# A change to a kernel

A Trainium2 kernel in raw Bass for eight cores. Each change is traced through the code before it is run; then its result is given, and at the end why.

## The inputs

From the reference program:

~~~python
kernel_name = 'mk_seq_preln_d1_jaxref_1024_e58395'
def setup_inputs(seed: int = 0):
    np.random.seed(seed)
    _w = jnp.asarray
    def _L0_attn_setup():
        import jax, jax.numpy as jnp
        import numpy as np
        DIM = 1024
        HEADS = 16
        key = jax.random.key(seed)
        k1, k2, k3, k4 = jax.random.split(key, 4)
        x = jax.random.normal(k1, (4, 4096, DIM), dtype=jnp.float32)
        W_qkv = jax.random.normal(k2, (3 * DIM, DIM), dtype=jnp.float32) * (1.0 / np.sqrt(DIM))
        W_proj = jax.random.normal(k3, (DIM, DIM), dtype=jnp.float32) * (1.0 / np.sqrt(DIM))
        b_proj = jax.random.normal(k4, (DIM,), dtype=jnp.float32) * 0.01
        return {'x': x, 'W_qkv': W_qkv, 'W_proj': W_proj, 'b_proj': b_proj}
    _L0_attn_in = _L0_attn_setup()
    def _L0_ffn_setup():
        import jax, jax.numpy as jnp
        import numpy as np
        B, S, D, O, E, K = (4, 2048, 1024, 1024, 8, 2)
        key = jax.random.key(seed)
        ks = jax.random.split(key, 5)
        scale_in = 1.0 / np.sqrt(D)
        x = jax.random.normal(ks[0], (B, S, D), dtype=jnp.float32)
        gate_w = jax.random.uniform(ks[1], (E, D), jnp.float32, -scale_in, scale_in)
        gate_b = jax.random.uniform(ks[2], (E,), jnp.float32, -scale_in, scale_in)
        expert_w = jax.random.uniform(ks[3], (E, D, O), jnp.float32, -scale_in, scale_in)
        expert_b = jax.random.uniform(ks[4], (E, O), jnp.float32, -scale_in, scale_in)
        return {'x': x, 'gate_w': gate_w, 'gate_b': gate_b, 'expert_w': expert_w, 'expert_b': expert_b}
    _L0_ffn_in = _L0_ffn_setup()
    _d = {
        "L0_attn_x": _L0_attn_in["x"],
        "L0_attn_W_qkv": _L0_attn_in["W_qkv"],
        "L0_attn_W_proj": _L0_attn_in["W_proj"],
        "L0_attn_b_proj": _L0_attn_in["b_proj"],
        "L0_ffn_gate_w": _L0_ffn_in["gate_w"],
        "L0_ffn_gate_b": _L0_ffn_in["gate_b"],
        "L0_ffn_expert_w": _L0_ffn_in["expert_w"],
        "L0_ffn_expert_b": _L0_ffn_in["expert_b"],
    }
    _x0 = _d["L0_attn_x"]
    _d["L0_attn_x"] = jax.random.normal(jax.random.fold_in(jax.random.key(seed), 1), (32, 2048, 1024), dtype=_x0.dtype)
    del _x0
    return _d
~~~

## The kernel

This version passes the check below. Parts that the changes do not touch are left out, as marked.

~~~python
import numpy as np
import concourse.bass as bass
import concourse.mybir as mybir
F32 = mybir.dt.float32
BF16 = mybir.dt.bfloat16
I32 = mybir.dt.int32
U8 = mybir.dt.uint8
AF = mybir.ActivationFunctionType
ALU = mybir.AluOpType
AX = mybir.AxisListType
SBUF_BYTES = 229376
SBUF_BASE = 16384 + 512
B, S, D, H, E, O = 4, 2048, 1024, 16, 8, 1024
N = B * S
DT, NT, NCH, TPC, CH = D // 128, S // 128, 4, 4, 512
NPAIR = H // 2
TT = B * NT
NC = TT // TPC
EPS, ZEPS = 1e-5, 1e-6
J = (N + E * 127) // 128
BLK = N // 128
TROWS = 2 * (E + 1) * BLK
SPARE = 2 * E * 128
NX1, NX2, NN2, NXG, NZ = 3, 5, 2, 6, 9
WE = DT * O * 2
BIG = 8388608.0
def build():
    nc = bass.Bass("TRN2", target_bir_lowering=False,
                   dynamic_dma_scratch_size=16384)
    def dram(name, shape, dt, kind):
        return nc.dram_tensor(name, shape, dt, kind=kind).ap()
# ... lines 32 to 44 left out
    ln2s = dram("ln2s", [N, D], BF16, "Internal")
# ... lines 46 to 49 left out
    cur = [SBUF_BASE]
    def at(name, shape, dt, offset):
        return nc.alloc_sbuf_tensor_at(name, shape, dt, offset=offset).ap()
    def bump(name, shape, dt, nbytes):
        a = at(name, shape, dt, cur[0])
        cur[0] = (cur[0] + nbytes + 31) & ~31
        return a
# ... lines 57 to 67 left out
    kvT = bump("kvT", [128, D], BF16, 2048)
    assert cur[0] >= a0 + E * WE
    m_at = cur[0]
    mt = bump("mt", [128, NPAIR * D], BF16, WE)
    q_at = cur[0]
    q_s = [bump(f"q{i}", [128, DT * CH], BF16, 8192) for i in range(2)]
    x2_at = cur[0]
    x2 = [bump(f"x2_{i}", [128, D], F32, 4096) for i in range(NX2)]
    n2_at = cur[0]
    nrm2 = [bump(f"nrm2_{i}", [128, D], BF16, 2048) for i in range(NN2)]
    l2T = [bump(f"l2T{i}", [128, D], BF16, 2048) for i in range(2)]
    r_s = [bump(f"r{i}", [128, 512], F32, 2048) for i in range(2)]
    bp_bc = bump("bp_bc", [128, D], F32, 4096)
    s_at = cur[0]
    sq = [bump(f"sq{i}", [128, 512], F32, 2048) for i in range(2)]
    ks = bump("ks", [128, D], BF16, 2048)
    cb = bump("cb_s", [128, 512], BF16, 1024)
    cf = bump("cf_s", [128, 500], F32, 2000)
# ... lines 86 to 92 left out
    st2 = bump("st2", [128, 4 * 12], F32, 192)
    mv2 = bump("mv2", [128, 4 * 2], F32, 32)
    rs2 = bump("rs2", [128, 4], F32, 16)
    lg = bump("lg", [128, 32], F32, 128)
    ga = bump("ga", [128, 32], F32, 128)
    gm = bump("gm", [128, 16], F32, 64)
    ed = bump("ed", [128, 4], F32, 16)
    oh = [bump(f"oh{i}", [128, 64], BF16, 128) for i in range(2)]
    pre = [bump(f"pre{i}", [128, 64], BF16, 128) for i in range(2)]
    rt = bump("rt", [128, 64], F32, 256)
    rowf = bump("rowf", [128, 8], F32, 32)
    ridx = [bump(f"ridx{i}", [128, 8], I32, 32) for i in range(2)]
    ent = [bump(f"ent{i}", [128, 16], F32, 64) for i in range(2)]
    cnt = bump("cnt", [128, 16], F32, 64)
    cum = bump("cum", [128, 16], F32, 64)
    gj = bump("gj", [128, 8], F32, 32)
    ecol = bump("ecol", [128, 2], BF16, 4)
    gidx = bump("gidx", [128, 2], I32, 8)
    assert cur[0] <= SBUF_BYTES, cur[0]
    stage = [at(f"stage{i}", [128, DT * 512], F32, o)
             for i, o in enumerate((wp_at, m_at, q_at, x2_at))]
    wall = at("wall", [128, E * WE], U8, a0)
    we = [wall[:, e * WE:(e + 1) * WE].bitcast(BF16) for e in range(E)]
    eb8 = at("eb8", [128, E * O * 2], U8, m_at)
    ebb = eb8.bitcast(BF16)
    z = [at(f"z{i}", [128, D], F32, x2_at + i * 4096 if i < NX2 else q_at + (i - NX2) * 4096)
         for i in range(NZ)]
    xg = [at(f"xg{i}", [128, D], BF16, n2_at + i * 2048) for i in range(NXG)]
    xT = [at(f"xT{i}", [128, D], BF16, n2_at + (NXG + i) * 2048) for i in range(2)]
    assert n2_at + (NXG + 2) * 2048 <= s_at
    tabg = [at(f"tabg{k}", [J, 256], F32, s_at + k * 1024) for k in range(2)]
    idxt = at("idxt", [128, 2 * J], I32, s_at + 2048)
    scr = at("scr", [128, 2 * J], F32, s_at + 2048 + 576)
    woff = at("woff", [1, 2 * J], I32, s_at + 4096)
    boff = at("boff", [1, 2 * J], I32, s_at + 4096 + 576)
    erow = at("erow", [1, 2 * J], F32, s_at + 4096 + 1152)
    ident, upper, ones, diag = (cb[:, i * 128:(i + 1) * 128] for i in range(4))
    base_c, tie_c, tok_c = cf[:, 0:64], cf[:, 64:72], cf[:, 72:136]
    j_c, kj_c, tri_c = cf[:, 136:137], cf[:, 137:139], cf[:, 139:203]
    identf = cf[:, 203:203 + 128]
    pk = [nc.alloc_psum_tensor(f"pk{i}", [128, 512], F32).ap() for i in range(8)]
    p6b, p7b = pk[6].bitcast(BF16), pk[7].bitcast(BF16)
    sem = nc.alloc_semaphore
    d_cb, d_cf, d_stg = sem("d_cb"), sem("d_cf"), [sem(f"d_stg{i}") for i in range(8)]
    d_x1 = [sem(f"d_x1_{i}") for i in range(NX1)]
    d_x2 = [sem(f"d_x2_{i}") for i in range(NX2)]
    d_st = [sem(f"d_st{i}") for i in range(NX2)]
    d_ln = [sem(f"d_ln{i}") for i in range(NN2)]
    d_pre, d_we, d_eb = sem("d_pre"), sem("d_we"), sem("d_eb")
    d_w, d_gw, d_cast, d_ecast = sem("d_w"), sem("d_gw"), sem("d_cast"), sem("d_ecast")
    d_sc = [sem("d_sc0"), sem("d_sc1")]
    d_tg = sem("d_tg")
    d_xg = [sem(f"d_xg{i}") for i in range(NXG)]
    d_o = [sem(f"d_o{i}") for i in range(NZ)]
    p_t1, p_kv, p_out, p_q = sem("p_t1"), sem("p_kv"), sem("p_out"), sem("p_q")
    p_d, p_kt, p_45, p_t2 = sem("p_d"), sem("p_kt"), sem("p_45"), sem("p_t2")
    p_g, p_rk, p_cnt, p_er = sem("p_g"), sem("p_rk"), sem("p_cnt"), sem("p_er")
    p_tab, p_tb, p_e = sem("p_tab"), sem("p_tb"), sem("p_e")
    v_seq, v_ini, v_wkv = sem("v_seq"), sem("v_ini"), sem("v_wkv")
    v_s1, v_n1, v_t1, v_ve = sem("v_s1"), sem("v_n1"), sem("v_t1"), sem("v_ve")
    v_kz, v_kvb, v_ks, v_kvt = sem("v_kz"), sem("v_kvb"), sem("v_ks"), sem("v_kvt")
    v_mul, v_45, v_s2, v_n2 = sem("v_mul"), sem("v_45"), sem("v_s2"), sem("v_n2")
    v_lg, v_ed, v_oh, v_rk, v_ent = sem("v_lg"), sem("v_ed"), sem("v_oh"), sem("v_rk"), sem("v_ent")
    v_gi, v_off, v_tab, v_eb, v_o = sem("v_gi"), sem("v_off"), sem("v_tab"), sem("v_eb"), sem("v_o")
    a_seq, a_r1, a_sq, a_kx = sem("a_seq"), sem("a_r1"), sem("a_sq"), sem("a_kx")
    a_qx, a_ln, a_r, a_t2 = sem("a_qx"), sem("a_ln"), sem("a_r"), sem("a_t2")
    a_r2, a_ed, a_tb = sem("a_r2"), sem("a_ed"), sem("a_tb")
    g_bp, g_xg = sem("g_bp"), sem("g_xg")
    order01 = [("kv", u, fc) for fc in range(4) for u in range(3)]
    order7 = [("n1", 0), ("n1", 1), ("n1", 2), ("n1", 3)]
    def order_p(v):
        if v > 0:
            order7.append(("n2", v - 1))
    for b in range(B):
        for t in range(NT):
            u = b * NT + t
            if u >= 3:
                order01 += [("kv", u, fc) for fc in range(4)]
                if t < NT - 1:
                    order7.append(("n1", u + 1))
            if b > 0 and t < TPC:
                order_p((b - 1) * NT + 12 + t)
        order01 += [("q", b * 32 + f) for f in range(DT)]
# ... lines 176 to 196 left out
    def pos_m(b, p, oc):
        return b * 48 + p * 2 + oc
    def pos_pj(v, oc):
        return (v // NT) * 48 + 16 + (v % NT) * 2 + oc
    def sync_program(eng):
        def load_x1(u):
            if u >= NX1:
                eng.wait_ge(v_n1, u - NX1 + 1)
            eng.dma_start(x1[u % NX1], x_d[u * 128:(u + 1) * 128, :]).then_inc(d_x1[u % NX1], 16)
        def load_x2(v):
            if v >= NX2:
                eng.wait_ge(d_st[v % NX2], 16 * (v // NX2))
            eng.dma_start(x2[v % NX2], x_d[v * 128:(v + 1) * 128, :]).then_inc(d_x2[v % NX2], 16)
        def store(v):
            eng.wait_ge(v_n2, v + 1)
            eng.dma_start(out_d[v * 128:(v + 1) * 128, :], x2[v % NX2]).then_inc(d_st[v % NX2], 16)
            eng.dma_start(ln2s[v * 128:(v + 1) * 128, :], nrm2[v % NN2]).then_inc(d_ln[v % NN2], 16)
        def p_step(v):
            if v > 0:
                store(v - 1)
            if v + 3 < TT:
                load_x2(v + 3)
        load_x1(0)
# ... lines 220 to 232 left out
        for b in range(B):
            for t in range(NT):
                u = b * NT + t
                if 3 <= u and u + 4 < TT:
                    load_x1(u + 4)
                if u == 8:
                    eng.dma_start(tabr, pad_d).then_inc(d_pre, 16)
                if b > 0 and t < TPC:
                    p_step((b - 1) * NT + 12 + t)
            for ch in range(NCH - 1):
                for m in range(TPC):
                    p_step(b * NT + ch * TPC + m)
        for m in range(TPC):
            p_step(TT - TPC + m)
        store(TT - 1)
        eng.wait_ge(p_45, 48 * B)
        eng.wait_ge(d_ecast, 16)
        eng.wait_ge(v_tab, 1)
        eng.dma_start(ebb, scr_eb.partition_broadcast(128)).then_inc(d_eb, 16)
    def gpsimd_program(eng):
        def add_bias(v):
            eng.wait_ge(d_x2[v % NX2], 16 * (v // NX2 + 1))
            eng.tensor_tensor(x2[v % NX2], x2[v % NX2], bp_bc, op=ALU.add).then_inc(g_bp, 1)
        def scatter(v):
            c, m = v // TPC, v % TPC
            eng.wait_ge(v_ent, c + 1)
            if v == 0:
                eng.wait_ge(d_pre, 16)
            for i in range(2 * m, 2 * m + 2):
                eng.indirect_dma_start(
                    tab, bass.IndirectOffsetOnAxis(ap=ridx[c % 2][:, i:i + 1], axis=0),
                    ent[c % 2][:, 2 * i:2 * i + 2], None).then_inc(d_sc[c % 2], 16)
        def p_step(v):
            if v + 2 < TT:
                add_bias(v + 2)
            if v >= 9:
                scatter(v - 9 if v < TT - 1 else v - 8)
            if v == TT - 2:
                scatter(v - 8)
            if v % 4 == 1 and v // 4 < E:
                e = v // 4
                for i in range(4):
                    eng.dma_start(
                        scr_we[e][i].rearrange("p (t n) -> p t n", t=4),
                        ew_d[e].rearrange("(t p) n -> p t n", p=128)[
                            :, i % 2 * 4:i % 2 * 4 + 4, i // 2 * 512:(i // 2 + 1) * 512]).then_inc(d_cast, 16)
# ... lines 279 to 295 left out
                for m in range(TPC):
                    p_step(b * NT + ch * TPC + m)
        for m in range(TPC):
            p_step(TT - TPC + m)
        for v in range(TT - 8, TT):
            scatter(v)
        eng.wait_ge(v_mul, 8 * NC)
        for i in range(4, NXG):
            eng.memset(xg[i], 0.0).then_inc(g_xg, 1)
        eng.wait_ge(d_sc[0], 16 * 8 * NC // 2)
        eng.wait_ge(d_sc[1], 16 * 8 * NC // 2)
        eng.wait_ge(v_gi, 1)
        for k in range(2):
            eng.indirect_dma_start(
                tabg[k], None, tabr,
                bass.IndirectOffsetOnAxis(ap=gidx[0:J, k:k + 1], axis=0)).then_inc(d_tg, 16)
        for i in range(NX2):
            eng.wait_ge(d_st[i], 16 * ((TT - 1 - i) // NX2 + 1))
        for i in range(NN2):
            eng.wait_ge(d_ln[i], 16 * ((TT - 1 - i) // NN2 + 1))
        eng.wait_ge(p_t2, TT)
        eng.wait_ge(g_xg, NXG - 4)
        eng.wait_ge(v_tab, 1)
        bound = eng.to_reg(N - 1)
        def gather_x(j):
            if j >= NXG:
                eng.wait_ge(p_tb, j - NXG + 1)
            eng.indirect_dma_start(
                xg[j % NXG], None, ln2s,
                bass.IndirectOffsetOnAxis(ap=idxt[:, j:j + 1], axis=0),
                bounds_check=bound, oob_is_err=False).then_inc(d_xg[j % NXG], 16)
        def put(j):
            eng.wait_ge(v_o, j + 1)
            eng.indirect_dma_start(
                out_d, bass.IndirectOffsetOnAxis(ap=idxt[:, j:j + 1], axis=0),
                z[j % NZ], None, compute_op=ALU.add).then_inc(d_o[j % NZ], 16)
        for j in range(2 * J):
            gather_x(j)
            if j - 5 == J:
                for i in range(NZ):
                    eng.wait_ge(d_o[i], 16 * ((J - 1 - i) // NZ + 1))
            if j >= 5:
                put(j - 5)
        for j in range(2 * J - 5, 2 * J):
# ... lines 340 to 342 left out
    def tensor_program(eng):
        def free01(x):
            i = pos01[x]
            if i >= 2:
                y = order01[i - 2]
                if y in ve_no:
                    eng.wait_ge(v_ve, ve_no[y])
                else:
                    eng.wait_ge(a_sq, sq_no[y])
            return pk[i % 2]
        def free7(x):
            i = pos7[x]
            if i > 0:
                kind, n = order7[i - 1]
                eng.wait_ge({"n1": v_t1, "n2": a_t2, "kv": v_kvt}[kind], n + 1)
        def tr1(u):
            eng.wait_ge(v_n1, u + 1)
            free7(("n1", u))
            for dt in range(DT):
                inst = eng.transpose(p7b[:, dt * 128:(dt + 1) * 128],
                                     nrm1[u % 2][:, dt * 128:(dt + 1) * 128], ident)
            inst.then_inc(p_t1, 1)
# ... lines 365 to 376 left out
        def outer(u):
            eng.wait_ge(a_kx, max(kx_no["kv", u, 0], kx_no["kv", u, 1]))
            eng.wait_ge(v_ve, max(ve_no["kv", u, 2], ve_no["kv", u, 3]))
            eng.wait_ge(v_kz, u // NT + 1)
            for h in range(H):
                p = h // 2
                inst = eng.matmul(
                    pk[2 + p // 4][(h % 2) * 64:(h % 2) * 64 + 64, (p % 4) * 65:(p % 4) * 65 + 65],
                    kt[u % 3][:, h * 64:(h + 1) * 64], vt[u % 3][:, h * 65:(h + 1) * 65],
                    start=False, stop=(u % NT == NT - 1), skip_group_check=True)
            inst.then_inc(p_out, 1)
        def q(i):
            f, ch = i % 8, (i // 8) % 4
            if i == 0:
                eng.wait_ge(d_w, 32)
            bank = free01(("q", i))
            for dt in range(DT):
                inst = eng.matmul(
                    bank, wq[:, dt * D + f * 128:dt * D + (f + 1) * 128],
                    lnx[ch][:, dt * CH:(dt + 1) * CH],
                    start=(dt == 0), stop=(dt == DT - 1))
            inst.then_inc(p_q, 1)
        def den(i):
            f, n = i % 8, i // 8
            eng.wait_ge(a_qx, i + 1)
            eng.wait_ge(v_ks, n // 4 + 1)
            if i >= 2:
                eng.wait_ge(a_ln, i - 1)
            eng.matmul(pk[2 + i % 2], ks[:, f * 128:(f + 1) * 128],
                       q_s[n % 2][:, f * CH:(f + 1) * CH],
                       start=True, stop=True).then_inc(p_d, 1)
        def kv_transpose(b):
            eng.wait_ge(v_kvb, b + 1)
            free7(("kv", b))
            for p in range(NPAIR):
                inst = eng.transpose(p7b[:, p * 128:(p + 1) * 128],
                                     kvbd[:, p * 128:(p + 1) * 128], ident)
            inst.then_inc(p_kt, 1)
        def m_pair(b, p):
            eng.wait_ge(v_kvt, b + 1)
            for oc in range(2):
                i = pos_m(b, p, oc)
                if i >= 2:
                    eng.wait_ge(v_45, i - 1)
                eng.matmul(pk[4 + oc], kvT[:, p * 128:(p + 1) * 128],
                           wp[:, p * D + oc * 512:p * D + (oc + 1) * 512],
                           start=True, stop=True).then_inc(p_45, 1)
        def proj(v):
            n, m = v // 4, v % 4
            for part in (range(DT - 1), range(DT - 1, DT)):
                eng.wait_ge(v_mul, n * 8 + part[-1] + 1)
                for oc in range(2):
                    if part[0] == 0:
                        eng.wait_ge(v_45, pos_pj(v, oc) - 1)
                    for ct in part:
                        inst = eng.matmul(
                            pk[4 + oc], q_s[n % 2][:, ct * CH + m * 128:ct * CH + (m + 1) * 128],
                            mt[:, ct * D + oc * 512:ct * D + (oc + 1) * 512],
                            start=(ct == 0), stop=(ct == DT - 1))
                    if part[0] > 0:
                        inst.then_inc(p_45, 1)
        def tr2(v):
            eng.wait_ge(v_n2, v + 1)
            free7(("n2", v))
            for dt in range(DT):
                inst = eng.transpose(p7b[:, dt * 128:(dt + 1) * 128],
                                     nrm2[v % NN2][:, dt * 128:(dt + 1) * 128], ident)
            inst.then_inc(p_t2, 1)
        def gate(v):
            m = v % 4
            eng.wait_ge(a_t2, v + 1)
            if v == 0:
                eng.wait_ge(d_gw, 16)
            if m == 0 and v > 0:
                eng.wait_ge(v_lg, v // 4)
            if m == 3 and v > 4:
                eng.wait_ge(v_rk, v // 4)
            for dt in range(DT):
                inst = eng.matmul(pk[6][:, m * E:(m + 1) * E],
                                  l2T[v % 2][:, dt * 128:(dt + 1) * 128],
                                  gw[:, dt * E:(dt + 1) * E],
                                  start=(dt == 0), stop=(dt == DT - 1))
            inst.then_inc(p_g, 1)
        def rank(c):
            eng.wait_ge(v_oh, c + 1)
            eng.matmul(pk[6][:, 64:128], upper, oh[c % 2], start=True, stop=False)
            eng.matmul(pk[6][:, 64:128], ones, pre[c % 2], start=False, stop=True).then_inc(p_rk, 1)
        def p_step(v):
            proj(v)
            if v > 0:
                tr2(v - 1)
            if v >= 2 and v <= TT - 4:
                gate(v - 2)
            if v >= 8 and v % 4 == 0:
                rank((v - 8) // 4)
            if v >= TT - 4:
                gate(v - 1)
            if v == TT - 1:
                rank(NC - 2)
        eng.wait_ge(d_cb, 16)
        tr1(0)
        tr1(1)
        tr1(2)
        for fc in range(4):
            for u in range(3):
# ... lines 482 to 486 left out
        for b in range(B):
# ... lines 488 to 523 left out
            for ch in range(NCH - 1):
                for m in range(TPC):
# ... lines 526 to 531 left out
                    p_step(v)
                    if b + 1 < B and (ch, m) == (NCH - 2, TPC - 1):
                        tr1((b + 1) * NT)
            den(b * 32 + 31)
# ... lines 536 to 538 left out
        gate(TT - 1)
        rank(NC - 1)
        eng.wait_ge(a_t2, TT)
        eng.matmul(pk[7][:, 0:16], ones, pre[NC % 2][:, 0:16], start=True, stop=True).then_inc(p_cnt, 1)
        eng.wait_ge(v_gi, 1)
        for k in range(2):
            inst = eng.matmul(pk[7][0:1, k * J:(k + 1) * J], ecol[:, k:k + 1], ident[:, 0:J],
                              start=True, stop=True)
        inst.then_inc(p_er, 1)
        eng.wait_ge(d_tg, 32)
        eng.wait_ge(v_rk, NC)
        for k in range(2):
            pairs = tabg[k].rearrange("j (s x) -> j x s", x=2)
            for x in range(2):
                inst = eng.transpose(pk[6][:, (x * 2 + k) * J:(x * 2 + k + 1) * J],
                                     pairs[:, x, :], identf[0:J, 0:J])
        inst.then_inc(p_tab, 1)
        regs = [[eng.alloc_register(f"pe_off{s}_{i}") for i in range(8)] for s in range(2)]
        def load_regs(j):
            n = min(8, 2 * J - j)
            eng.load(regs[(j // 8) % 2][0:n], woff[0:1, j:j + n])
        def release(value):
            eng.free_register(eng.get_value_cache().lookup(value).val)
        def tile_transpose(j):
            eng.wait_ge(d_xg[j % NXG], 16 * (j // NXG + 1))
            if j >= 2:
                eng.wait_ge(a_tb, j - 1)
            else:
                eng.wait_ge(v_off, 1)
                eng.wait_ge(v_tab, 1)
            for dt in range(DT):
                inst = eng.transpose((p6b, p7b)[j % 2][:, dt * 128:(dt + 1) * 128],
                                     xg[j % NXG][:, dt * 128:(dt + 1) * 128], ident)
            inst.then_inc(p_tb, 1)
        eng.wait_ge(v_off, 1)
        load_regs(0)
        tile_transpose(0)
        eng.wait_ge(d_we, 16 * E)
        for j in range(2 * J):
# ... lines 578 to 580 left out
            if j >= 3:
                eng.wait_ge(v_o, j - 2)
            else:
                eng.wait_ge(v_45, 48 * B)
                eng.wait_ge(a_ln, 32 * B)
# ... lines 586 to 600 left out
    def vector_program(eng):
        seq = [0]
        def chain(inst):
            inst.then_inc(v_seq, 1)
            seq[0] += 1
            eng.wait_ge(v_seq, seq[0])
        def stats(x, st, mv, t, done):
            s = st[:, (t % 4) * 12:(t % 4 + 1) * 12]
            eng.bn_stats(s[:, 0:6], x[:, 0:512])
            chain(eng.bn_stats(s[:, 6:12], x[:, 512:1024]))
            eng.bn_aggr(mv[:, (t % 4) * 2:(t % 4) * 2 + 2], s).then_inc(done, 1)
        def stats1(u):
            eng.wait_ge(d_x1[u % NX1], 16 * (u // NX1 + 1))
            stats(x1[u % NX1], st1, mv1, u, v_s1)
        def norm1(u):
            eng.wait_ge(a_r1, u + 1)
            if u >= 2:
                eng.wait_ge(p_t1, u - 1)
            eng.tensor_scalar(nrm1[u % 2], x1[u % NX1], scalar1=mv1[:, (u % 4) * 2:(u % 4) * 2 + 1],
                              scalar2=rs1[:, u % 4:u % 4 + 1], op0=ALU.subtract,
                              op1=ALU.mult).then_inc(v_n1, 1)
        def cast(fc):
            for h in range(2):
                eng.wait_ge(d_stg[fc * 2 + h], 16)
                eng.tensor_copy(
                    wkv.rearrange("p (t n) -> p t n", t=DT)[:, h * 4:h * 4 + 4, fc * 512:(fc + 1) * 512],
                    stage[fc][:, h * 2048:(h + 1) * 2048].rearrange("p (t n) -> p t n", t=4)
                ).then_inc(v_wkv, 1)
        def evac1(u):
            t = u % NT
            eng.wait_ge(p_t1, u + 1)
            if t == 0 and u > 0:
                eng.wait_ge(p_q, 32 * (u // NT))
            eng.tensor_copy(
                lnx[t // TPC].rearrange("p (dt s) -> p dt s", dt=DT)[
                    :, :, t % TPC * 128:(t % TPC + 1) * 128],
                p7b.rearrange("p (dt n) -> p dt n", n=128)).then_inc(v_t1, 1)
        def v_evac(u, fc):
            x = ("kv", u, fc)
            eng.wait_ge(p_kv, kv_done[x])
            if u >= 3:
                eng.wait_ge(p_out, u - 2)
            h0 = (fc - 2) * 8
            eng.tensor_copy(
                vt[u % 3].rearrange("p (h x) -> p h x", x=65)[:, h0:h0 + 8, 0:64],
                pk[pos01[x] % 2].rearrange("p (h x) -> p h x", x=64)).then_inc(v_ve, 1)
        def zero_kv(b):
            if b > 0:
                eng.wait_ge(a_ln, 32 * b)
            eng.memset(pk[2][:, 0:260], 0.0)
            eng.memset(pk[3][:, 0:260], 0.0).then_inc(v_kz, 1)
        def kv_evac(b):
            eng.wait_ge(p_out, (b + 1) * NT)
# ... lines 654 to 664 left out
            eng.tensor_tensor(ks.rearrange("p (q x) -> p q x", x=128),
                              diag.unsqueeze(1).broadcast_to([128, NPAIR, 128]),
                              ksum.unsqueeze(2).broadcast_to([128, NPAIR, 128]),
                              op=ALU.mult).then_inc(v_ks, 1)
            eng.wait_ge(p_kt, b + 1)
            eng.tensor_copy(kvT, p7b).then_inc(v_kvt, 1)
        def m_evac(b, p):
            for oc in range(2):
                eng.wait_ge(p_45, pos_m(b, p, oc) + 1)
                eng.tensor_copy(mt[:, p * D + oc * 512:p * D + (oc + 1) * 512],
                                pk[4 + oc]).then_inc(v_45, 1)
        def q_mul(i):
            f, n = i % 8, i // 8
            eng.wait_ge(a_r, i + 1)
            eng.wait_ge(p_d, i + 1)
            s = q_s[n % 2][:, f * CH:(f + 1) * CH]
            eng.tensor_tensor(s, s, r_s[i % 2], op=ALU.mult).then_inc(v_mul, 1)
        def resid(v):
            eng.wait_ge(g_bp, v + 1)
            for oc in range(2):
                eng.wait_ge(p_45, pos_pj(v, oc) + 1)
                s = x2[v % NX2][:, oc * 512:(oc + 1) * 512]
                eng.tensor_tensor(s, s, pk[4 + oc], op=ALU.add).then_inc(v_45, 1)
            eng.wait_ge(v_45, pos_pj(v, 1) + 1)
            stats(x2[v % NX2], st2, mv2, v, v_s2)
        def norm2(v):
            eng.wait_ge(a_r2, v + 1)
            if v >= NN2:
                eng.wait_ge(p_t2, v - NN2 + 1)
                eng.wait_ge(d_ln[v % NN2], 16 * (v // NN2))
            eng.tensor_scalar(nrm2[v % NN2], x2[v % NX2], scalar1=mv2[:, (v % 4) * 2:(v % 4) * 2 + 1],
                              scalar2=rs2[:, v % 4:v % 4 + 1], op0=ALU.subtract,
                              op1=ALU.mult).then_inc(v_n2, 1)
        def logits(c):
            eng.wait_ge(p_g, 4 * (c + 1))
            if c == 0:
                eng.wait_ge(d_cf, 48)
            eng.tensor_tensor(lg.rearrange("p (m e) -> p m e", e=E),
                              pk[6][:, 0:32].rearrange("p (m e) -> p m e", e=E),
                              gbb.unsqueeze(1).broadcast_to([128, 4, E]),
                              op=ALU.add).then_inc(v_lg, 1)
        def choose(c, k):
            l3 = lg.rearrange("p (m e) -> p m e", e=E)
            g3 = ga.rearrange("p (m e) -> p m e", e=E)
            o4 = oh[c % 2].rearrange("p (m k e) -> p m k e", k=2, e=E)
            tie = tie_c.unsqueeze(1).broadcast_to([128, 4, E])
            m1, m2, c1 = gm[:, 0:4], gm[:, 4:8], gm[:, 8:12]
            def per_e(ap):
                return ap.unsqueeze(2).broadcast_to([128, 4, E])
            mx = (m1, m2)[k]
            if k == 0:
                eng.wait_ge(v_lg, c + 1)
                if c >= 1:
                    eng.wait_ge(p_rk, c)
            chain(eng.tensor_reduce(mx, l3, axis=AX.X, op=ALU.max))
            chain(eng.tensor_tensor(g3, l3, per_e(mx), op=ALU.is_equal))
            chain(eng.tensor_tensor(g3, g3, tie, op=ALU.mult))
            chain(eng.tensor_reduce(c1, g3, axis=AX.X, op=ALU.max))
            chain(eng.tensor_tensor(o4[:, :, k, :], g3, per_e(c1), op=ALU.is_equal))
            if k == 0:
                chain(eng.scalar_tensor_tensor(l3, o4[:, :, 0, :], -1e30, l3,
                                               op0=ALU.mult, op1=ALU.add))
                return
            eng.tensor_tensor(ed, m2, m1, op=ALU.subtract).then_inc(v_ed, 1)
            for m in range(4):
                nxt = pre[c % 2][:, (m + 1) * 16:(m + 2) * 16] if m < 3 else pre[(c + 1) % 2][:, 0:16]
                inst = eng.tensor_tensor(nxt, pre[c % 2][:, m * 16:(m + 1) * 16],
                                         oh[c % 2][:, m * 16:(m + 1) * 16], op=ALU.add)
                if m < 3:
                    chain(inst)
            inst.then_inc(v_oh, 1)
        def ranks(c):
            eng.wait_ge(p_rk, c + 1)
            eng.tensor_tensor(rt, pk[6][:, 64:128], base_c, op=ALU.add).then_inc(v_rk, 1)
        def place(c):
            e4 = ent[c % 2].rearrange("p (m k x) -> p m k x", k=2, x=2)
            c1 = gm[:, 8:12]
            if c >= 2:
                eng.wait_ge(d_sc[c % 2], 16 * 8 * (c // 2))
            eng.tensor_copy(e4[:, :, :, 0], tok_c[:, 4 * c:4 * c + 4].unsqueeze(2).broadcast_to([128, 4, 2]))
            eng.wait_ge(a_ed, c + 1)
            chain(eng.tensor_scalar(c1, ed, scalar1=1.0, scalar2=None, op0=ALU.add))
            chain(eng.reciprocal(c1, c1))
            eng.tensor_copy(e4[:, :, 0, 1], c1)
            eng.tensor_tensor(e4[:, :, 1, 1], c1, ed, op=ALU.mult)
            eng.wait_ge(v_rk, c + 1)
            chain(eng.tensor_tensor(rt, rt, oh[c % 2], op=ALU.mult))
            chain(eng.tensor_reduce(rowf, rt.rearrange("p (x e) -> p x e", e=E), axis=AX.X, op=ALU.add))
            eng.tensor_copy(ridx[c % 2], rowf).then_inc(v_ent, 1)
        def p_first(v):
            if v >= 5 and v % 4 == 1 and v < TT - 4:
                logits((v - 5) // 4)
            if v >= 8 and v % 4 == 0:
                ranks((v - 8) // 4)
            resid(v)
            norm2(v)
        def p_last(v):
            if v >= 5 and v % 4 == 1 and v < TT - 4:
                choose((v - 5) // 4, 0)
            if v >= 6 and v % 4 == 2 and v < TT - 4:
                choose((v - 6) // 4, 1)
            if v >= 8 and v % 4 == 0:
                place((v - 8) // 4)
        kv_done = {x: i + 1 for i, x in enumerate(y for y in order01 if y[0] == "kv")}
        for i in range(3):
# ... lines 770 to 798 left out
        for b in range(B):
# ... lines 800 to 831 left out
            for ch in range(NCH - 1):
                for m in range(TPC):
                    i = (b * 4 + ch + 1) * 8 + 2 * m
                    v = b * NT + ch * TPC + m
                    if (ch, m) != (0, 0):
                        p_first(v - 1)
                    q_mul(i - 1)
                    q_mul(i)
                    if (ch, m) != (0, 0):
                        p_last(v - 1)
                    if b + 1 < B and (ch, m) == (NCH - 2, TPC - 1):
                        evac1((b + 1) * NT)
            q_mul(b * 32 + 31)
        for v in range(TT - 5, TT):
            if v == TT - 3:
                logits(NC - 2)
            if v == TT - 1:
                ranks(NC - 2)
            p_first(v)
            p_last(v)
            if v == TT - 3:
                choose(NC - 2, 0)
                choose(NC - 2, 1)
            if v == TT - 1:
                place(NC - 2)
        logits(NC - 1)
        choose(NC - 1, 0)
        choose(NC - 1, 1)
        ranks(NC - 1)
        place(NC - 1)
        eng.wait_ge(p_cnt, 1)
        chain(eng.tensor_scalar(cnt, pk[7][:, 0:16], scalar1=1.0 / 128, scalar2=127.0 / 256,
                                op0=ALU.mult, op1=ALU.add))
        chain(eng.tensor_scalar(cnt, cnt, scalar1=BIG, scalar2=None, op0=ALU.add))
        chain(eng.tensor_scalar(cnt, cnt, scalar1=BIG, scalar2=None, op0=ALU.subtract))
        sums = ga.rearrange("p (a b) -> p a b", a=4)
        tri = tri_c.rearrange("p (e f) -> p e f", e=E)
        for k in range(2):
            chain(eng.tensor_tensor(rt.rearrange("p (e f) -> p e f", e=E),
                                    cnt[:, k * E:(k + 1) * E].unsqueeze(1).broadcast_to([128, E, E]),
                                    tri, op=ALU.mult))
            chain(eng.tensor_reduce(cum[:, k * E:(k + 1) * E], rt.rearrange("p (e f) -> p e f", e=E),
                                    axis=AX.X, op=ALU.add))
        chain(eng.tensor_scalar(cum, cum, scalar1=j_c, scalar2=None, op0=ALU.is_le))
        chain(eng.tensor_reduce(gj[:, 0:2], cum.rearrange("p (k e) -> p k e", e=E), axis=AX.X, op=ALU.add))
        eng.tensor_copy(ecol, gj[:, 0:2])
        chain(eng.tensor_tensor(cum, cum, cnt, op=ALU.mult))
        chain(eng.tensor_reduce(gj[:, 2:4], cum.rearrange("p (k e) -> p k e", e=E), axis=AX.X, op=ALU.add))
        chain(eng.scalar_tensor_tensor(gj[:, 4:6], gj[:, 0:2], float(BLK), kj_c, op0=ALU.mult, op1=ALU.add))
        eng.tensor_tensor(gidx, gj[:, 4:6], gj[:, 2:4], op=ALU.subtract).then_inc(v_gi, 1)
        eng.wait_ge(p_er, 1)
        chain(eng.tensor_scalar(erow, pk[7][0:1, 0:2 * J], scalar1=float(E - 1), scalar2=None, op0=ALU.min))
        eng.tensor_scalar(boff, erow, scalar1=float(O * 2), scalar2=None, op0=ALU.mult)
        eng.tensor_scalar(woff, erow, scalar1=float(WE), scalar2=None, op0=ALU.mult).then_inc(v_off, 1)
        eng.wait_ge(p_tab, 1)
        eng.tensor_copy(idxt, pk[6][:, 0:2 * J])
        eng.tensor_copy(scr, pk[6][:, 2 * J:4 * J]).then_inc(v_tab, 1)
        regs = [eng.alloc_register(f"dve_off{i}") for i in range(8)]
        def bias(j):
            if j % 8 == 0:
                n = min(8, 2 * J - j)
                eng.load(regs[0:n], boff[0:1, j:j + n])
            off = eng.snap(regs[j % 8], min_val=0, max_val=(E - 1) * O * 2,
                           guaranteed_mod_val=0, out_of_modulus=O * 2)
            if j >= NZ:
                eng.wait_ge(d_o[j % NZ], 16 * (j // NZ))
            elif j < NX2:
                eng.wait_ge(d_st[j], 16 * ((TT - 1 - j) // NX2 + 1))
            eng.tensor_scalar(z[j % NZ], eb8[:, bass.ds(off, O * 2)].bitcast(BF16),
                              scalar1=scr[:, j:j + 1], scalar2=None,
                              op0=ALU.mult).then_inc(v_eb, 1)
            for value in (off + m_at, off):
                eng.free_register(eng.get_value_cache().lookup(value).val)
        def add_expert(j):
            eng.wait_ge(v_eb, j + 1)
            for oc in range(2):
                eng.wait_ge(p_e, 2 * j + oc + 1)
                s = z[j % NZ][:, oc * 512:(oc + 1) * 512]
                inst = eng.scalar_tensor_tensor(s, pk[(j % 3) * 2 + oc], scr[:, j:j + 1], s,
                                                op0=ALU.mult, op1=ALU.add)
            inst.then_inc(v_o, 1)
        eng.wait_ge(v_off, 1)
        eng.wait_ge(v_tab, 1)
        eng.wait_ge(d_eb, 16)
        bias(0)
        for j in range(2 * J):
            if j + 1 < 2 * J:
                bias(j + 1)
            add_expert(j)
    def scalar_program(eng):
        seq = [0]
        sqs = [0]
        def chain(inst):
            inst.then_inc(a_seq, 1)
            seq[0] += 1
            eng.wait_ge(a_seq, seq[0])
        def rstd(mv, rs, t, ready, done):
            eng.wait_ge(ready, t + 1)
            r = rs[:, t % 4:t % 4 + 1]
            chain(eng.activation(r, mv[:, (t % 4) * 2 + 1:(t % 4) * 2 + 2], AF.Ln, bias=eps_s[:, 0:1]))
            eng.activation(r, r, AF.Exp, scale=-0.5).then_inc(done, 1)
        def rstd1(u):
            rstd(mv1, rs1, u, v_s1, a_r1)
        def gauss(x, dst, done):
            s = sq[sqs[0] % 2]
            sqs[0] += 1
            eng.activation(s, pk[pos01[x] % 2], AF.Square).then_inc(a_sq, 1)
            eng.wait_ge(a_sq, sqs[0])
            eng.activation(dst, s, AF.Exp, scale=-0.5).then_inc(done, 1)
        def k_tile(u, fc):
            eng.wait_ge(p_kv, kv_done["kv", u, fc])
            if u >= 3:
                eng.wait_ge(p_out, u - 2)
            gauss(("kv", u, fc), kt[u % 3][:, fc * 512:(fc + 1) * 512], a_kx)
        def q_tile(i):
            f, n = i % 8, i // 8
            eng.wait_ge(p_q, i + 1)
            if n >= 2:
                eng.wait_ge(p_45, pos_pj((n - 2) * 4 + 3, 1) + 1)
            gauss(("q", i), q_s[n % 2][:, f * CH:(f + 1) * CH], a_qx)
        def recip(i):
            eng.wait_ge(p_d, i + 1)
            if i >= 2:
                eng.wait_ge(v_mul, i - 1)
            eng.activation(r_s[i % 2], pk[2 + i % 2], AF.Ln, bias=eps_s[:, 1:2]).then_inc(a_ln, 1)
            eng.wait_ge(a_ln, i + 1)
            eng.activation(r_s[i % 2], r_s[i % 2], AF.Exp, scale=-1.0).then_inc(a_r, 1)
        def evac2(v):
            eng.wait_ge(p_t2, v + 1)
            if v >= 2:
                eng.wait_ge(p_g, v - 1)
            eng.copy(l2T[v % 2], p7b).then_inc(a_t2, 1)
        def rstd2(v):
            rstd(mv2, rs2, v, v_s2, a_r2)
        def load_experts(which):
            for e in which:
                eng.dma_start(we[e].rearrange("p (i n) -> p i n", i=4),
                              scr_we[e].rearrange("i p n -> p i n")).then_inc(d_we, 16)
        def score(c):
            eng.wait_ge(v_ed, c + 1)
            eng.activation(ed, ed, AF.Exp).then_inc(a_ed, 1)
# ... lines 973 to 987 left out
        for b in range(B):
# ... lines 989 to 1020 left out
            for ch in range(NCH - 1):
                for m in range(TPC):
# ... lines 1023 to 1027 left out
                    recip(i - 1)
                    if (ch, m) != (0, 0) and v % 4 == 0 and v >= 8:
                        score((v - 8) // 4)
                    q_tile(i + 1)
                    recip(i)
                    if v > 0:
                        evac2(v - 1)
                if b == B - 1 and ch == 0:
                    load_experts((4,))
            recip(b * 32 + 31)
        load_experts((5, 6))
        for m in range(TPC):
            v = TT - TPC + m
            rstd2(v - 1)
            evac2(v - 1)
            if v == TT - 4:
                score(NC - 3)
            if v == TT - 2:
                score(NC - 2)
        rstd2(TT - 1)
        evac2(TT - 1)
        score(NC - 1)
        for j in range(2 * J):
            eng.wait_ge(p_tb, j + 1)
            if j >= 2:
                eng.wait_ge(p_e, 2 * (j - 1))
            else:
                eng.wait_ge(p_g, TT)
            eng.copy(xT[j % 2], (p6b, p7b)[j % 2]).then_inc(a_tb, 1)
# ... lines 1057 to 1063 left out
def prep_inputs(x, W_qkv, W_proj, b_proj, gate_w, gate_b, expert_w, expert_b):
# ... lines 1065 to 1084 left out
    cf[:, 0:64] = np.tile(ke, 4)[None, :]
# ... lines 1086 to 1100 left out
_NC_CACHE = {}
def _get_program():
    if "nc" not in _NC_CACHE:
        _NC_CACHE["nc"] = build()
    return _NC_CACHE["nc"]
# ... lines 1106 to 1129 left out
~~~

## The check

Each version is built for the chip and then run in the instruction-level simulator with its race detector on. The run must end, and the outputs must be finite and agree with the reference within bounds. A version can fail by a data race, a semaphore race, a deadlock, NaN or inf, wrong values, a read of memory that it has not written, or a refusal by the build. The simulator fills memory that was never written with NaN and refuses most reads of bytes that still belong to an earlier tile. The race detector takes semaphore waits and drains, with what follows from them, as order. Queue order serves between TensorE's matmuls and transposes, except in the row-tile case below; on another engine it does not order a compute instruction's write after an earlier compute instruction's read, whatever the distance. It also counts as data races, when nothing orders them, two engines on one PSUM bank and 32-partition quadrant, reads included; two matmuls from different row tiles of one tiling mode into one bank and quadrant; and two Pool instructions in which different Q7 cores both read or both write the same 16 partitions, the cores being counted from each operand's start partition. A wait on an engine's compute instruction covers its earlier compute instructions. Most reads of SBUF or PSUM bytes last written under another tensor's name are refused, padding included.

## Change 1, to the kernel above

~~~diff
--- before.py
+++ after.py
@@ -76,6 +76,7 @@
     n2_at = cur[0]
     nrm2 = [bump(f"nrm2_{i}", [128, D], BF16, 2048) for i in range(NN2)]
     l2T = [bump(f"l2T{i}", [128, D], BF16, 2048) for i in range(2)]
+    r_at = cur[0]
     r_s = [bump(f"r{i}", [128, 512], F32, 2048) for i in range(2)]
     bp_bc = bump("bp_bc", [128, D], F32, 4096)
     s_at = cur[0]
@@ -103,12 +104,12 @@
     rowf = bump("rowf", [128, 8], F32, 32)
     ridx = [bump(f"ridx{i}", [128, 8], I32, 32) for i in range(2)]
     ent = [bump(f"ent{i}", [128, 16], F32, 64) for i in range(2)]
-    cnt = bump("cnt", [128, 16], F32, 64)
-    cum = bump("cum", [128, 16], F32, 64)
-    gj = bump("gj", [128, 8], F32, 32)
+    cnts = bump("cnts", [128, 16], F32, 64)
+    own = bump("own", [128, 2], F32, 8)
     ecol = bump("ecol", [128, 2], BF16, 4)
     gidx = bump("gidx", [128, 2], I32, 8)
     assert cur[0] <= SBUF_BYTES, cur[0]
+    nrm2 += [at(f"nrm2_{NN2 + i}", [128, D], BF16, r_at + i * 2048) for i in range(2)]
     stage = [at(f"stage{i}", [128, DT * 512], F32, o)
              for i, o in enumerate((wp_at, m_at, q_at, x2_at))]
     wall = at("wall", [128, E * WE], U8, a0)
@@ -141,7 +142,7 @@
     d_pre, d_we, d_eb = sem("d_pre"), sem("d_we"), sem("d_eb")
     d_w, d_gw, d_cast, d_ecast = sem("d_w"), sem("d_gw"), sem("d_cast"), sem("d_ecast")
     d_sc = [sem("d_sc0"), sem("d_sc1")]
-    d_tg = sem("d_tg")
+    d_tg = [sem("d_tg0"), sem("d_tg1")]
     d_xg = [sem(f"d_xg{i}") for i in range(NXG)]
     d_o = [sem(f"d_o{i}") for i in range(NZ)]
     p_t1, p_kv, p_out, p_q = sem("p_t1"), sem("p_kv"), sem("p_out"), sem("p_q")
@@ -157,7 +158,9 @@
     a_seq, a_r1, a_sq, a_kx = sem("a_seq"), sem("a_r1"), sem("a_sq"), sem("a_kx")
     a_qx, a_ln, a_r, a_t2 = sem("a_qx"), sem("a_ln"), sem("a_r"), sem("a_t2")
     a_r2, a_ed, a_tb = sem("a_r2"), sem("a_ed"), sem("a_tb")
-    g_bp, g_xg = sem("g_bp"), sem("g_xg")
+    g_bp = sem("g_bp")
+    def nrm2_of(v):
+        return nrm2[NN2 + v - (TT - 2)] if v >= TT - 2 else nrm2[v % NN2]
     order01 = [("kv", u, fc) for fc in range(4) for u in range(3)]
     order7 = [("n1", 0), ("n1", 1), ("n1", 2), ("n1", 3)]
     def order_p(v):
@@ -210,7 +213,7 @@
         def store(v):
             eng.wait_ge(v_n2, v + 1)
             eng.dma_start(out_d[v * 128:(v + 1) * 128, :], x2[v % NX2]).then_inc(d_st[v % NX2], 16)
-            eng.dma_start(ln2s[v * 128:(v + 1) * 128, :], nrm2[v % NN2]).then_inc(d_ln[v % NN2], 16)
+            eng.dma_start(ln2s[v * 128:(v + 1) * 128, :], nrm2_of(v)).then_inc(d_ln[v % NN2], 16)
         def p_step(v):
             if v > 0:
                 store(v - 1)
@@ -247,7 +250,6 @@
         store(TT - 1)
         eng.wait_ge(p_45, 48 * B)
         eng.wait_ge(d_ecast, 16)
-        eng.wait_ge(v_tab, 1)
         eng.dma_start(ebb, scr_eb.partition_broadcast(128)).then_inc(d_eb, 16)
     def gpsimd_program(eng):
         def add_bias(v):
@@ -299,22 +301,18 @@
             p_step(TT - TPC + m)
         for v in range(TT - 8, TT):
             scatter(v)
-        eng.wait_ge(v_mul, 8 * NC)
-        for i in range(4, NXG):
-            eng.memset(xg[i], 0.0).then_inc(g_xg, 1)
         eng.wait_ge(d_sc[0], 16 * 8 * NC // 2)
         eng.wait_ge(d_sc[1], 16 * 8 * NC // 2)
         eng.wait_ge(v_gi, 1)
         for k in range(2):
             eng.indirect_dma_start(
                 tabg[k], None, tabr,
-                bass.IndirectOffsetOnAxis(ap=gidx[0:J, k:k + 1], axis=0)).then_inc(d_tg, 16)
+                bass.IndirectOffsetOnAxis(ap=gidx[0:J, k:k + 1], axis=0)).then_inc(d_tg[k], 16)
         for i in range(NX2):
             eng.wait_ge(d_st[i], 16 * ((TT - 1 - i) // NX2 + 1))
         for i in range(NN2):
             eng.wait_ge(d_ln[i], 16 * ((TT - 1 - i) // NN2 + 1))
         eng.wait_ge(p_t2, TT)
-        eng.wait_ge(g_xg, NXG - 4)
         eng.wait_ge(v_tab, 1)
         bound = eng.to_reg(N - 1)
         def gather_x(j):
@@ -330,6 +328,8 @@
                 out_d, bass.IndirectOffsetOnAxis(ap=idxt[:, j:j + 1], axis=0),
                 z[j % NZ], None, compute_op=ALU.add).then_inc(d_o[j % NZ], 16)
         for j in range(2 * J):
+            if j == J - 1:
+                eng.wait_ge(v_tab, 4)
             gather_x(j)
             if j - 5 == J:
                 for i in range(NZ):
@@ -440,7 +440,7 @@
             free7(("n2", v))
             for dt in range(DT):
                 inst = eng.transpose(p7b[:, dt * 128:(dt + 1) * 128],
-                                     nrm2[v % NN2][:, dt * 128:(dt + 1) * 128], ident)
+                                     nrm2_of(v)[:, dt * 128:(dt + 1) * 128], ident)
             inst.then_inc(p_t2, 1)
         def gate(v):
             m = v % 4
@@ -463,6 +463,8 @@
             eng.matmul(pk[6][:, 64:128], ones, pre[c % 2], start=False, stop=True).then_inc(p_rk, 1)
         def p_step(v):
             proj(v)
+            if v == TT - 1:
+                rank(NC - 2)
             if v > 0:
                 tr2(v - 1)
             if v >= 2 and v <= TT - 4:
@@ -471,8 +473,6 @@
                 rank((v - 8) // 4)
             if v >= TT - 4:
                 gate(v - 1)
-            if v == TT - 1:
-                rank(NC - 2)
         eng.wait_ge(d_cb, 16)
         tr1(0)
         tr1(1)
@@ -545,14 +545,16 @@
             inst = eng.matmul(pk[7][0:1, k * J:(k + 1) * J], ecol[:, k:k + 1], ident[:, 0:J],
                               start=True, stop=True)
         inst.then_inc(p_er, 1)
-        eng.wait_ge(d_tg, 32)
-        eng.wait_ge(v_rk, NC)
         for k in range(2):
+            eng.wait_ge(d_tg[k], 16)
+            if k == 0:
+                eng.wait_ge(v_rk, NC)
+            else:
+                eng.wait_ge(v_off, 1)
             pairs = tabg[k].rearrange("j (s x) -> j x s", x=2)
             for x in range(2):
-                inst = eng.transpose(pk[6][:, (x * 2 + k) * J:(x * 2 + k + 1) * J],
-                                     pairs[:, x, :], identf[0:J, 0:J])
-        inst.then_inc(p_tab, 1)
+                inst = eng.transpose(pk[6 + k][:, x * J:(x + 1) * J], pairs[:, x, :], identf[0:J, 0:J])
+            inst.then_inc(p_tab, 1)
         regs = [[eng.alloc_register(f"pe_off{s}_{i}") for i in range(8)] for s in range(2)]
         def load_regs(j):
             n = min(8, 2 * J - j)
@@ -565,7 +567,7 @@
                 eng.wait_ge(a_tb, j - 1)
             else:
                 eng.wait_ge(v_off, 1)
-                eng.wait_ge(v_tab, 1)
+                eng.wait_ge(v_tab, 2 * j + 2)
             for dt in range(DT):
                 inst = eng.transpose((p6b, p7b)[j % 2][:, dt * 128:(dt + 1) * 128],
                                      xg[j % NXG][:, dt * 128:(dt + 1) * 128], ident)
@@ -689,10 +691,12 @@
             stats(x2[v % NX2], st2, mv2, v, v_s2)
         def norm2(v):
             eng.wait_ge(a_r2, v + 1)
-            if v >= NN2:
+            if v >= TT - 2:
+                eng.wait_ge(v_mul, 8 * NC)
+            elif v >= NN2:
                 eng.wait_ge(p_t2, v - NN2 + 1)
                 eng.wait_ge(d_ln[v % NN2], 16 * (v // NN2))
-            eng.tensor_scalar(nrm2[v % NN2], x2[v % NX2], scalar1=mv2[:, (v % 4) * 2:(v % 4) * 2 + 1],
+            eng.tensor_scalar(nrm2_of(v), x2[v % NX2], scalar1=mv2[:, (v % 4) * 2:(v % 4) * 2 + 1],
                               scalar2=rs2[:, v % 4:v % 4 + 1], op0=ALU.subtract,
                               op1=ALU.mult).then_inc(v_n2, 1)
         def logits(c):
@@ -752,11 +756,15 @@
             chain(eng.tensor_reduce(rowf, rt.rearrange("p (x e) -> p x e", e=E), axis=AX.X, op=ALU.add))
             eng.tensor_copy(ridx[c % 2], rowf).then_inc(v_ent, 1)
         def p_first(v):
+            if v == TT - 1:
+                ranks(NC - 2)
             if v >= 5 and v % 4 == 1 and v < TT - 4:
                 logits((v - 5) // 4)
             if v >= 8 and v % 4 == 0:
                 ranks((v - 8) // 4)
             resid(v)
+            if v == TT - 1:
+                place(NC - 2)
             norm2(v)
         def p_last(v):
             if v >= 5 and v % 4 == 1 and v < TT - 4:
@@ -843,49 +851,46 @@
                         evac1((b + 1) * NT)
             q_mul(b * 32 + 31)
         for v in range(TT - 5, TT):
+            p_first(v)
+            if v == TT - 4:
+                logits(NC - 2)
+            p_last(v)
+            if v == TT - 4:
+                choose(NC - 2, 0)
             if v == TT - 3:
-                logits(NC - 2)
-            if v == TT - 1:
-                ranks(NC - 2)
-            p_first(v)
-            p_last(v)
-            if v == TT - 3:
-                choose(NC - 2, 0)
                 choose(NC - 2, 1)
-            if v == TT - 1:
-                place(NC - 2)
         logits(NC - 1)
         choose(NC - 1, 0)
         choose(NC - 1, 1)
         ranks(NC - 1)
         place(NC - 1)
         eng.wait_ge(p_cnt, 1)
+        cnt, cum, gj = pk[7][:, 16:32], pk[7][:, 32:48], pk[7][:, 48:54]
+        sums = pk[7][:, 64:192].rearrange("p (k e f) -> p k e f", e=E, f=E)
         chain(eng.tensor_scalar(cnt, pk[7][:, 0:16], scalar1=1.0 / 128, scalar2=127.0 / 256,
                                 op0=ALU.mult, op1=ALU.add))
         chain(eng.tensor_scalar(cnt, cnt, scalar1=BIG, scalar2=None, op0=ALU.add))
         chain(eng.tensor_scalar(cnt, cnt, scalar1=BIG, scalar2=None, op0=ALU.subtract))
-        sums = ga.rearrange("p (a b) -> p a b", a=4)
-        tri = tri_c.rearrange("p (e f) -> p e f", e=E)
-        for k in range(2):
-            chain(eng.tensor_tensor(rt.rearrange("p (e f) -> p e f", e=E),
-                                    cnt[:, k * E:(k + 1) * E].unsqueeze(1).broadcast_to([128, E, E]),
-                                    tri, op=ALU.mult))
-            chain(eng.tensor_reduce(cum[:, k * E:(k + 1) * E], rt.rearrange("p (e f) -> p e f", e=E),
-                                    axis=AX.X, op=ALU.add))
+        chain(eng.tensor_tensor(
+            sums, cnt.rearrange("p (k f) -> p k f", f=E).unsqueeze(2).broadcast_to([128, 2, E, E]),
+            tri_c.rearrange("p (e f) -> p e f", e=E).unsqueeze(1).broadcast_to([128, 2, E, E]), op=ALU.mult))
+        eng.tensor_copy(cnts, cnt)
+        chain(eng.tensor_reduce(cum.rearrange("p (k e) -> p k e", e=E), sums, axis=AX.X, op=ALU.add))
+        eng.scalar_tensor_tensor(cnt, cum, j_c, cnts, op0=ALU.is_le, op1=ALU.mult)
         chain(eng.tensor_scalar(cum, cum, scalar1=j_c, scalar2=None, op0=ALU.is_le))
         chain(eng.tensor_reduce(gj[:, 0:2], cum.rearrange("p (k e) -> p k e", e=E), axis=AX.X, op=ALU.add))
         eng.tensor_copy(ecol, gj[:, 0:2])
-        chain(eng.tensor_tensor(cum, cum, cnt, op=ALU.mult))
-        chain(eng.tensor_reduce(gj[:, 2:4], cum.rearrange("p (k e) -> p k e", e=E), axis=AX.X, op=ALU.add))
-        chain(eng.scalar_tensor_tensor(gj[:, 4:6], gj[:, 0:2], float(BLK), kj_c, op0=ALU.mult, op1=ALU.add))
-        eng.tensor_tensor(gidx, gj[:, 4:6], gj[:, 2:4], op=ALU.subtract).then_inc(v_gi, 1)
+        eng.tensor_reduce(gj[:, 2:4], cnt.rearrange("p (k e) -> p k e", e=E), axis=AX.X, op=ALU.add)
+        chain(eng.scalar_tensor_tensor(own, gj[:, 0:2], float(BLK), kj_c, op0=ALU.mult, op1=ALU.add))
+        eng.tensor_tensor(gidx, own, gj[:, 2:4], op=ALU.subtract).then_inc(v_gi, 1)
         eng.wait_ge(p_er, 1)
         chain(eng.tensor_scalar(erow, pk[7][0:1, 0:2 * J], scalar1=float(E - 1), scalar2=None, op0=ALU.min))
         eng.tensor_scalar(boff, erow, scalar1=float(O * 2), scalar2=None, op0=ALU.mult)
         eng.tensor_scalar(woff, erow, scalar1=float(WE), scalar2=None, op0=ALU.mult).then_inc(v_off, 1)
-        eng.wait_ge(p_tab, 1)
-        eng.tensor_copy(idxt, pk[6][:, 0:2 * J])
-        eng.tensor_copy(scr, pk[6][:, 2 * J:4 * J]).then_inc(v_tab, 1)
+        for k in range(2):
+            eng.wait_ge(p_tab, k + 1)
+            eng.tensor_copy(idxt[:, k * J:(k + 1) * J], pk[6 + k][:, 0:J]).then_inc(v_tab, 1)
+            eng.tensor_copy(scr[:, k * J:(k + 1) * J], pk[6 + k][:, J:2 * J]).then_inc(v_tab, 1)
         regs = [eng.alloc_register(f"dve_off{i}") for i in range(8)]
         def bias(j):
             if j % 8 == 0:
@@ -911,7 +916,7 @@
                                                 op0=ALU.mult, op1=ALU.add)
             inst.then_inc(v_o, 1)
         eng.wait_ge(v_off, 1)
-        eng.wait_ge(v_tab, 1)
+        eng.wait_ge(v_tab, 4)
         eng.wait_ge(d_eb, 16)
         bias(0)
         for j in range(2 * J):
@@ -1035,7 +1040,7 @@
                 if b == B - 1 and ch == 0:
                     load_experts((4,))
             recip(b * 32 + 31)
-        load_experts((5, 6))
+        load_experts((5,))
         for m in range(TPC):
             v = TT - TPC + m
             rstd2(v - 1)
@@ -1045,6 +1050,7 @@
             if v == TT - 2:
                 score(NC - 2)
         rstd2(TT - 1)
+        load_experts((6,))
         evac2(TT - 1)
         score(NC - 1)
         for j in range(2 * J):
~~~

### Trace

1. The diff in order.
 - `r_at` marks r_s. `nrm2_2`/`nrm2_3` are placed over r0/r1, chosen by `nrm2_of` for v = 62, 63.
 - `cnt`, `cum`, `gj` leave SBUF for pk[7]; `cnts` and `own` are new.
 - `d_tg` becomes two semaphores; `g_xg` and the memsets of xg[4], xg[5] go.
 - SP drops `v_tab` before the `ebb` load; Pool waits `v_tab` 4 at j = J-1.
 - PE moves `rank(NC - 2)` ahead of `tr2(62)` and `gate(62)`. Table transposes split over pk[6] and pk[7], `p_tab` up to 2, `v_tab` up to 4.
 - DVE moves `ranks(14)`, `place(14)`, `logits(14)`, `choose(14, ·)`, and rewrites the count arithmetic.
 - ACT delays the load of expert 6.

2. Constants: TT = 64, NC = 16, J = (8192 + 1016)//128 = 71, NN2 = 2, NX2 = 5. SBUF shrinks: 64+64+32 bytes become 64+8 (rounded to 32), so no space question arises.

3. Do nrm2_2/nrm2_3 clobber live r_s? `norm2(62)` waits `v_mul, 8 * NC` = 128, and q_mul runs for i = 0..127, so every reader of r_s is finished. The ACT writes of r_s precede those through `a_r`. Closed by that wait.

4. Are the nrm2 buffers free before gather_x overwrites them as xg[4] and xg[5]? n2_at + 4*2048 is r_at. Pool waits `p_t2, TT` and d_ln[0], d_ln[1] to 16*32 each; store(62) and store(63) still post on d_ln[0] and d_ln[1], and 32 stores per semaphore give 512. The last DVE wait on d_ln[0] is 16*30 in norm2(60), ahead of store(62). No intermediate wait remains to be met by the wrong store.

5. Does the lost memset expose stale bytes? Rows out of bounds leave xg as it was. xg[4] and xg[5] now hold finite bf16 from nrm2_2/3, and blocks 0..5 belong to expert 0 when its first-choice count reaches 768; about 8192/8 = 1024 are expected. Padding in those blocks is improbable, though data decides it.

6. The `ebb` load covers m_at, 16384 bytes, over mt. SP waits `p_45, 48 * B` = 192, which is every proj matmul, and `d_ecast`. The dropped `v_tab` guarded nothing in that region.

7. DVE order near the end: p_first(60), logits(14), p_last(60), choose(14,0), p_first(61), choose(14,1), p_first(62), then p_first(63). logits(14) needs p_g = 60: PE p_step(60) issues gate(58), rank(13), gate(59), and gate(59) waits v_rk 14, given by ranks(13) inside p_first(60). No cycle. ranks(14) at the head of p_first(63) needs p_rk 15; PE reaches rank(14) after proj(63), which needs v_45 only through resid(62). No cycle there either.

8. Is the bank pk[6] still kept to one engine around rank(14)? The old PE order in p_step(63) was proj(63), tr2(62), gate(62), rank(14), with `gate(63)` the next write to pk[6]. gate(63) has m = 3, so `if m == 3 and v > 4: eng.wait_ge(v_rk, v // 4)` waits 15, which is ranks(14). The new order is proj(63), rank(14), tr2(62), gate(62).
 gate(62) has m = 62 % 4 = 2, so neither the `m == 0` nor the `m == 3` wait applies. Its only wait is `a_t2, 63`.

9. Could that a_t2 wait imply ranks(14) by another path? evac2(62) waits `p_t2, 63` and `p_g, 61`. tr2(62) waits `v_n2, 63`, which is norm2(62) in p_first(62), ahead of ranks(14) in the DVE queue, and a_t2 62 through free7. On ACT the neighbours are rstd2(62), on v_s2 63 in p_first(62), and score(14), on v_ed 15 in choose(14,1). None follows ranks(14).
 So DVE's `tensor_tensor(rt, pk[6][:, 64:128], base_c, ...)` reads pk[6], all four quadrants, while PE's gate(62) may write pk[6][:, 16:24], all four quadrants. The Trainium skill's PSUM page says two engines on one bank and quadrant collide whatever the columns. Nothing orders this pair.

10. The remaining logic: is any VectorE input pair both from PSUM? The `sums` product takes cnt from pk[7] and tri_c from SBUF; the `scalar_tensor_tensor` takes cum from pk[7] with cnts and j_c from SBUF; `own` takes gj and kj_c; gidx takes own and gj. One PSUM tensor input each, and PSUM outputs are fp32. Legal.

11. Are the unchained instructions there safe? `eng.scalar_tensor_tensor(cnt, cum, j_c, cnts, ...)` carries no chain, and the next instruction is `chain(eng.tensor_scalar(cum, cum, ...))`, which writes cum. That is a write after an unwaited read on DVE, which queue order does not cover under the stated check. The old text had `chain` on every instruction whose input the next one overwrote. This is a second unordered pair, in pk[7][:, 32:48].

12. The rest of the tail. The tensor_copy into cnts is covered by the following chain. ecol matmuls write pk[7] only after v_gi, past the last DVE read there. k = 1 transposes wait v_off, after erow is read. tile_transpose(0) and (1) wait v_tab 2 and 4, so the evacuations of pk[6] and pk[7] precede them. Pool at j = 70 waits v_tab 4, before column 71 of idxt is used at j = 71.

13. The load of expert 6 depends on earlier scr_we casts whose ACT-side waits are partly left out; it stays on the same queue and only moves later.

14. Weighing: no deadlock or illegal operand was found, and arithmetic of the counts looks equivalent. Two pairs lack order: gate(62) against ranks(14) in bank 6, met first, and the write to cum behind its unwaited reader, present on every schedule. Both are accesses without order, so the forecast is that the race detector stops this version.

Verdict before the run: it fails with a data race (chance of passing: 4 in 100).

### Result

The version failed with a data race.

~~~text
PsumBankConflict: PSUM bank conflict (core 0): PE WRITE(pk6) and the earlier DVE READ(pk6) both use PSUM bank 6, partitions 0-31, and nothing orders them: the earlier instruction is DVE instruction #1455 and engine PE is only synchronized with DVE instructions through #1454.
Prior Instruction I-22793 : DVE TensorTensor out=[dt.float32@rt_101_set:[[64, 128], [1, 64]]] in=[dt.float32@pk6_set+64:[[512, 128], [1, 64]], dt.float32@cf_s_82_set:[[500, 128], [1, 64]]] op=AluOpType.add  update:S[v_rk]++1
Current Instruction I-10675 :  PE Matmult out=[dt.float32@pk6_set+16:[[512, 128], [1, 8]]] in=[dt.bfloat16@gw_83_set:[[64, 128], [1, 8]], dt.bfloat16@l2T0_73_set:[[1024, 128], [1, 128]]] start_tensor_calc=True stop_tensor_calc=False tile_size=(128, 128) tile_position=(0, 0) 
~~~

## Trying a fix

Step 9 found this pair. PE's write at `pk6+16`, 8 columns, is `gate(62)`; the prior DVE read at `pk6+64`, #1455, is `ranks(14)`, and PE is synchronized only through #1454. A repair can make `gate(62)` wait for `v_rk` 15. Step 11's unchained reader of `cum` gets its wait too.

~~~diff
--- before.py
+++ after.py
@@ -450,5 +450,5 @@
             if m == 0 and v > 0:
                 eng.wait_ge(v_lg, v // 4)
-            if m == 3 and v > 4:
+            if (m == 3 and v > 4) or v == TT - 2:
                 eng.wait_ge(v_rk, v // 4)
             for dt in range(DT):
@@ -877,5 +877,5 @@
         eng.tensor_copy(cnts, cnt)
         chain(eng.tensor_reduce(cum.rearrange("p (k e) -> p k e", e=E), sums, axis=AX.X, op=ALU.add))
-        eng.scalar_tensor_tensor(cnt, cum, j_c, cnts, op0=ALU.is_le, op1=ALU.mult)
+        chain(eng.scalar_tensor_tensor(cnt, cum, j_c, cnts, op0=ALU.is_le, op1=ALU.mult))
         chain(eng.tensor_scalar(cum, cum, scalar1=j_c, scalar2=None, op0=ALU.is_le))
         chain(eng.tensor_reduce(gj[:, 0:2], cum.rearrange("p (k e) -> p k e", e=E), axis=AX.X, op=ALU.add))
~~~

For v = 62, `v // 4` is 15, the count `ranks(14)` gives. PE issues `rank(14)` before that wait, and DVE reaches `ranks(14)` before `resid(63)`, so no cycle arises. The added `chain` completes the reader of `cum` before its overwrite, and `seq` counts it itself. The remaining risk is padding in xg[4] or xg[5], or an order that rests on left-out lines; both look small. Chance of passing: 86 in 100.

The patched version passed the check.

The run confirms that the patch leaves nothing for the check to report; the patched version was not run on a chip. The `v_rk` wait cures the race that step 9 found, and gives up any overlap of `gate(62)` with `ranks(14)`. The `chain` hunk was not run alone and no message named `cum`, so the need for it is not proven by a run. Whether padding rows fall in xg[4] or xg[5] depends on the data, so the pass speaks only for these inputs.

## Why change 1 failed

The deciding rule is in the check and in the Trainium skill's PSUM page: two engines on one bank and quadrant collide whatever the columns. Before the change `gate(62)` stood ahead of `rank(14)` on PE, and `ranks(14)` waits for that rank, so it came after the gate; `gate(63)` had its own `v_rk` wait. A chip run in which the two overlap can report an error and may read wrong data; not run.

The trace in hindsight. Steps 8 and 9 decided it. Step 1 overstates the DVE moves: the call of `ranks(14)` moves in the text, but in the queue it still stands between `norm2(62)` and `resid(63)`, and `choose(14,1)` still stands between `p_first(61)` and `p_first(62)`. The move that exposes the bank is the one of `rank(14)` on PE.

Step 14's second pair, from step 11, follows from the stated rule for a write after an unwaited read, but no run shown bears it out: the failing run stopped at bank 6, and the patched version already waits there.

Step 5 rests on likely token counts and step 13 on left-out casts; the pass raises no objection to either.

To carry over. When a producer is moved ahead of other writes to the same PSUM bank, check that each write now behind it is ordered, by its own wait or through other waits, with the other engine's accesses to the same bank and quadrant, even if the columns differ; a wait tied to one loop phase, such as `m == 3`, may no longer cover the first such write.
